# A change to a kernel

A Trainium2 kernel in raw Bass for eight cores. Each change is traced through the code before it is run; then its result is given, and at the end why.

## The inputs

From the reference program:

~~~python
kernel_name = 'mk_xattn_ffn_d1_seqx_r2_7c7620'
~~~

The reference program's inputs, by name, type and shape, before any split over the cores:

~~~text
x: float32 [4, 2048, 512]
ctx_1024: float32 [4, 77, 512]
fside_Bx16xSxS2_0: float32 [4, 16, 2048, 77]
L0_xattn_wq_w: float32 [512, 512]
L0_xattn_wk_w: float32 [512, 512]
L0_xattn_wv_w: float32 [512, 512]
L0_xattn_proj_w: float32 [512, 512]
L0_xattn_proj_b: float32 [512]
L0_ffn_w_fc: float32 [2048, 512]
L0_ffn_b_fc: float32 [2048]
L0_ffn_w_proj: float32 [512, 2048]
L0_ffn_b_proj: float32 [512]
~~~

## The kernel

This version passes the check below. Parts that the changes do not touch are left out, as marked.

~~~python
from contextlib import ExitStack
import numpy as np
import concourse.bass as bass
from concourse import mybir
ALU = mybir.AluOpType
ACT = mybir.ActivationFunctionType
AX_X = mybir.AxisListType.X
F32 = mybir.dt.float32
F32R = mybir.dt.float32r
BF16 = mybir.dt.bfloat16
I32 = mybir.dt.int32
CORES = 8
P = 128
# ... lines 14 to 20 left out
def at_least(eng, sem, value):
    if value > 0:
        eng.wait_ge(sem, value)
def xattn_ffn(nc, x, ctx_t, bias, wq, wk, wv, wp, proj_b, w_fc, b_fc, w_proj, b_proj, out, b_scratch):
    S, D = x.shape
    KEYS = ctx_t.shape[1]
    F = w_fc.shape[0]
    DC, FC = D // P, F // P
    HD = D // HEADS
    HG = P // HD
    G = HEADS // HG
    GK = HG * KEYS
# ... lines 33 to 36 left out
    PR = -(-HK // NPT)
# ... lines 38 to 44 left out
    TILES = S // P
    QT = 4
    NB, XB = F // BLOCK, D // BLOCK
    B_FC, B_PROJ, B_OUT, BS = 0, F // D, F // D + 1, F // D + 2
    BR = BS * D // P
    WCH = F // D
    WCHUNKS = 2 * (F // (WCH * P))
    assert TILES == 2 * QT and G == 4 and WCH == 4 and HG * HD == P and WCHUNKS == 8
    stack = ExitStack()
    with stack:
# ... lines 55 to 63 left out
        ident_bf = sb("ident_bf", [P, P], BF16)
        wq_hi = sb("wq_hi", [P, DC, D], F32R)
        wq_lo = sb("wq_lo", [P, DC, D], F32R)
        wp_hi = sb("wp_hi", [P, DC, D], F32R)
        wp_lo = sb("wp_lo", [P, DC, D], F32R)
        wfc_t = sb("wfc_t", [P, F // P, DC, P], BF16)
        wpj_t = sb("wpj_t", [P, FC, D], BF16)
# ... lines 71 to 75 left out
        x_all = sb("x_all", [P, TILES, D], F32)
        ones = sb("ones", [P, P], BF16)
        pick = sb("pick", [P, 2, P], BF16)
        b_rows = sb("b_rows", [P, 2, D], BF16)
        ctx_sb = sb("ctx_sb", [P, DC, KEYS], F32)
        v_rows = sb("v_rows", [P, HH, 2, VD], F32)
        bias_in = sb("bias_in", [P, 2, SC], F32)
        xn = sb("xn", [P, QT, D], F32)
        xn_hi = sb("xn_hi", [P, DC, QT * P], F32R)
        xn_lo = sb("xn_lo", [P, DC, QT * P], F32R)
        q_hi = sb("q_hi", [P, 2, G, QT * P], F32R)
        q_lo_first = sb("q_lo_first", [P, G, QT, P], F32R)
        prob = sb("prob", [P, 2, SC], F32)
        o_rows = sb("o_rows", [P, D], F32)
# ... lines 90 to 100 left out
        hid = sb("hid", [P, 2, F], F32)
        hq = sb("hq", [P, 2, F], BF16)
# ... lines 103 to 116 left out
        wk_raw, wv_raw = raw_fc[:, 0:DC, :], raw_fc[:, DC:, :]
# ... lines 118 to 122 left out
        hq_t = prob[:].rearrange("p a b -> p (a b)")[:, 0:F].bitcast(BF16).rearrange("p (s c n) -> p s c n", s=2, c=FC)
        xn2 = xn[:, 0:2, :]
        hid_slot = [hid[:, 0, :], hid[:, 1, :], pairs[:, 0:F]]
        xq = xn[:, 2, :].bitcast(BF16).rearrange("p (s d) -> p s d", s=2)
        xq_t = xn[:, 3, :].bitcast(BF16).rearrange("p (s c n) -> p s c n", s=2, c=DC)
        psum = stack.enter_context(nc.psum_tensor("psum", [P, 8 * 512], F32))
        banks = psum[:].rearrange("p (b n) -> p b n", b=8)
        bank = [banks[:, b, :] for b in range(8)]
        TP_BANKS, AV_BANK, TO_BANK, PJ_BANK = (5, 4), 6, 4, 5
# ... lines 132 to 138 stand in the diff
        ident_zero, ident_ready, zeroed = sem("ident_zero"), sem("ident_ready"), sem("zeroed")
        x_loaded = [sem(f"x_loaded{t}") for t in range(TILES)]
        wq_loaded = [sem(f"wq_loaded{i}") for i in range(2)]
        wk_loaded, wv_loaded, wp_loaded = sem("wk_loaded"), sem("wv_loaded"), sem("wp_loaded")
        ctx_loaded, b_loaded = sem("ctx_loaded"), sem("b_loaded")
        b_hi_ready, b_rest_ready, b_mid_ready = sem("b_hi_ready"), sem("b_rest_ready"), sem("b_mid_ready")
        ones_ready, pick_zeroed = sem("ones_ready"), sem("pick_zeroed")
        b_lo_ready, b_stored, b_rows_ready = sem("b_lo_ready"), sem("b_stored"), sem("b_rows_ready")
# ... lines 147 to 159 left out
        x2_ready = sem("x2_ready")
# ... lines 161 to 164 left out
        ln2_stats, ln2_moments, ln2_ve, ln2_rstd = sem("ln2_stats"), sem("ln2_moments"), sem("ln2_ve"), sem("ln2_rstd")
        ln2_scales = sem("ln2_scales")
        xn2_ready, x_amax, x_exp, x_mag = sem("xn2_ready"), sem("x_amax"), sem("x_exp"), sem("x_mag")
        x_sum_pool = sem("x_sum_pool")
        x_sum, xq_ready, t3_done, xq_t_ready = sem("x_sum"), sem("xq_ready"), sem("t3_done"), sem("xq_t_ready")
        u_done, gelu_ready = sem("u_done"), sem("gelu_ready")
        h_amax, h_exp, h_mag, h_sum = sem("h_amax"), sem("h_exp"), sem("h_mag"), sem("h_sum")
        hq_ready, t4_done, hq_t_ready = sem("hq_ready"), sem("t4_done"), sem("hq_t_ready")
# ... lines 173 to 181 stand in the diff
            first = U_PAIRS[(2 * t + hf) % 3][0]
            return banks[:, first:first + 2, :].rearrange("p b n -> p (b n)")
        def u_bank(t, k):
            return bank[U_PAIRS[(2 * t + k // 2) % 3][k % 2]]
        runs = []
        for c in range(NPT):
            i = STARTS[c] if c == 0 else STARTS[c - 1] + PR
            while i < STARTS[c] + PR:
# ... lines 190 to 195 left out
        def _(sp):
            def load_x(t):
                sp.dma_start(x_all[:, t, :], x[t * P:(t + 1) * P, :]).then_inc(x_loaded[t], 16)
            def load_weight(dst, src, loaded):
                sp.dma_start(dst, src.rearrange("(r p) d -> p r d", p=P)).then_inc(loaded, 16)
            def load_b(src, first, n):
                rows = slice(first * (D // P), (first + n) * (D // P))
                sp.dma_start(b_raw[rows], src.rearrange("(r n) -> r n", n=P)).then_inc(b_loaded, 16)
            def place_b():
# ... lines 205 to 208 left out
                slots = [(k, 0, B_FC + k) for k in range(F // D)] + [(0, 1, B_PROJ), (1, 1, B_OUT)]
                for i, side, k in slots:
                    sp.dma_start(b_rows[i * HD:i * HD + 3, side, :], b_scratch[:, k * D:(k + 1) * D]).then_inc(b_rows_ready, 16)
            def load_bias(t):
                at_least(sp, biased, 2 * (t - 1))
                sp.dma_start(bias_in[:, t % 2, :], bias[t * P:(t + 1) * P, :]).then_inc(bias_loaded[t % 2], 16)
            def load_chunk(c, hf):
                at_least(sp, wchunk_q, 2 * (c - 2) + hf + 1)
                half = slice(hf * (F // 2), (hf + 1) * (F // 2))
                if c < WCHUNKS // 2:
                    first = (c * WCH + hf * (WCH // 2)) * P
                    src = w_fc[first:first + F // D // 2 * P, :].rearrange("(r p) d -> p r d", p=P)
                    dst = hid[:, c % 2, half].rearrange("p (r d) -> p r d", r=WCH // 2)
                else:
                    r = c - WCHUNKS // 2
                    src, dst = w_proj[r * P:(r + 1) * P, half], hid[:, c % 2, half]
                sp.dma_start(dst, src).then_inc(wchunk_loaded[c % 2][hf], 16)
            def transpose_chunk(c, hf):
                sp.wait_ge(wchunk_q, 2 * c + hf + 1)
                if c < WCHUNKS // 2:
                    sp.wait_ge(v_done, 1)
                    first = c * WCH + hf * (WCH // 2)
                    dst = wfc_t[:, first:first + WCH // 2].rearrange("p r k m -> p (r k) m")
                else:
                    sp.wait_ge(wp_lo_ready, 1)
                    r = c - WCHUNKS // 2
                    dst = wpj_t[:, hf * (FC // 2):(hf + 1) * (FC // 2), r * P:(r + 1) * P]
                sp.dma_start_transpose(dst, hq[:, c % 2, hf * (F // 2):(hf + 1) * (F // 2)]
                                       ).then_inc(wchunk_out[c % 2][hf], 16)
            def place_values():
                sp.wait_ge(v_rows_ready, 1)
# ... lines 240 to 258 stand in the diff
            load_bias(1)
            load_chunk(1, 0)
            load_chunk(1, 1)
# ... lines 262 to 275 stand in the diff
                    sp.wait_ge(hq_ready, 4 * t + 2 * hf + 2)
                    sp.dma_start_transpose(hq_t[:, t % 2, hf * (FC // 2):(hf + 1) * (FC // 2), :],
                                           hq[:, t % 2, hf * (F // 2):(hf + 1) * (F // 2)]
                                           ).then_inc(hq_t_landed[t % 2][hf], 16)
            def store(t):
                sp.wait_ge(y_ready, t + 1)
                sp.dma_start(out[t * P:(t + 1) * P, :], x_all[:, t, :]).then_inc(y_stored, 16)
            sp.wait_ge(t2_done, G * TILES)
# ... lines 284 to 291 left out
        def _(pool):
# ... lines 293 to 296 left out
            nc.gpsimd.memset(ident_bf[:], 0.0).then_inc(ident_zero, 1)
            pool.wait_ge(ident_zero, 2)
            for m in (ident, ident_bf):
                nc.gpsimd.affine_select(out=m[:], in_=m[:], compare_op=ALU.not_equal, fill=1.0, base=0,
                                        pattern=[[-1, P]], channel_multiplier=1).then_inc(ident_ready, 1)
            def rstd1(pair):
                tiles = slice(pair * 2, (pair + 1) * 2)
                pool.wait_ge(ln1_moments, (pair + 1) * 2)
                nc.gpsimd.tensor_tensor(ve1[:, tiles], mv1[:, tiles, 1], eps[:], ALU.add).then_inc(ln1_ve, 1)
                pool.wait_ge(ln1_ve, pair + 1)
                nc.gpsimd.tensor_tensor(rs1[:, tiles], ve1[:, tiles], neg_half[:], ALU.pow).then_inc(ln1_rstd, 1)
# ... lines 308 to 311 left out
            def quantize_weights(c):
                pool.wait_ge(wchunk_mag, c + 1)
                for hf in range(2):
                    half = slice(hf * (F // 2), (hf + 1) * (F // 2))
                    w = by_block(hid[:, c % 2, half], NB // 2)
                    magic = spread(hmag[:, c % 2, hf * (NB // 2):(hf + 1) * (NB // 2)], NB // 2, BLOCK)
                    nc.gpsimd.tensor_tensor(w, w, magic, ALU.add).then_inc(wchunk_sum, 1)
                    at_least(pool, wchunk_out[c % 2][hf], 16 * (c // 2))
                    pool.wait_ge(wchunk_sum, 2 * c + hf + 1)
                    nc.gpsimd.tensor_tensor(by_block(hq[:, c % 2, half], NB // 2), w, magic,
                                            ALU.subtract).then_inc(wchunk_q, 1)
# ... lines 323 to 331 left out
            def rstd2(t):
                col = slice(t, t + 1)
# ... lines 334 to 340 left out
            def quantize_x(t):
                if t < DVE_X:
                    pool.wait_ge(x_sum, t + 1)
                else:
                    rows = by_block(xn2[:, t % 2, :], XB)
                    pool.wait_ge(x_mag, t + 1)
                    nc.gpsimd.tensor_tensor(rows, rows, spread(xmag[:, t % 2, :], XB, BLOCK), ALU.add).then_inc(x_sum_pool, 1)
                    pool.wait_ge(x_sum_pool, t - DVE_X + 1)
                at_least(pool, t3_done, t - 1)
                nc.gpsimd.tensor_tensor(by_block(xq[:, t % 2, :], XB), by_block(xn2[:, t % 2, :], XB),
                                        spread(xmag[:, t % 2, :], XB, BLOCK), ALU.subtract).then_inc(xq_ready, 1)
# ... lines 352 to 361 left out
            for side in range(2):
                nc.gpsimd.memset(pick[side * HD:side * HD + 3, side, :], 1.0).then_inc(ones_ready, 1)
            split_b()
            rstd1(2)
            rstd1(3)
            place_values()
            quantize_weights(0)
            pool.wait_ge(wp_hi_ready, 1)
# ... lines 370 to 381 stand in the diff
                else:
                    pool.wait_ge(wchunk_out[t][hf], 16 * (WCHUNKS // 2))
                for k in (2 * hf, 2 * hf + 1):
                    pool.wait_ge(h_sum, 4 * t + k + 1)
                    part = slice(k * D, (k + 1) * D)
                    nc.gpsimd.tensor_tensor(by_block(hq[:, t % 2, part], XB), by_block(hid_slot[t % 3][:, part], XB),
                                            spread(hmag[:, t % 2, k * XB:(k + 1) * XB], XB, BLOCK),
                                            ALU.subtract).then_inc(hq_ready, 1)
            quantize_hidden(0, 0)
            for t in range(1, TILES):
# ... lines 392 to 398 stand in the diff
        @block.scalar
        def _(act):
            def evacuate_xn(t):
                act.wait_ge(t1_done, t + 1)
                at_least(act, q_done, t // QT * G)
                cols = slice(t % QT * P, (t % QT + 1) * P)
                nc.scalar.copy(xn_hi[:, :, cols], bank[T1_BANKS[t]].rearrange("p (c n) -> p c n", c=DC)
                               ).then_inc(xn_hi_ready, 1)
            def evacuate_q(half, g, b):
                act.wait_ge(q_done, half * G + g + 1)
                nc.scalar.copy(q_hi[:, half, g, :], bank[b]).then_inc(q_hi_ready, 1)
            def exponentials(t, first, groups):
                for g in range(first, first + groups):
                    act.wait_ge(max_ready, 2 * t + g // 2 + 1)
                    for h in range(g * HG, (g + 1) * HG):
                        part = prob[:, t % 2, h * KEYS:(h + 1) * KEYS]
                        last = nc.scalar.activation(part, part, ACT.Exp, bias=nmx[:, t % 2, h:h + 1])
                    last.then_inc(exp_ready, 1)
            def evacuate_probs(t, g):
                if g == 0:
                    at_least(act, av_done, 2 * t)
                act.wait_ge(t2_done, G * t + g + 1)
                pieces = PIECES[g % 2]
                nc.scalar.copy(prob_t[0:PR, g // 2, pieces[0]:pieces[-1] + 1, :].rearrange("p c n -> p (c n)"),
                               bank[TP_BANKS[g % 2]][0:PR, 0:len(pieces) * P]).then_inc(prob_t_ready, 1)
            def evacuate_o(t):
                act.wait_ge(to_done, t + 1)
                at_least(act, pj_done, t)
                nc.scalar.copy(o_hi[:].rearrange("p a b -> p (a b)"), bank[TO_BANK]).then_inc(o_hi_ready, 1)
            def normalize2(t):
                act.wait_ge(ln2_scales, t + 1)
                at_least(act, xq_ready, t - 1)
                nc.scalar.activation(xn2[:, t % 2, :], x_all[:, t, :], ACT.Identity, bias=nmr2[:, t:t + 1],
                                     scale=rs2[:, t:t + 1]).then_inc(xn2_ready, 1)
            def evacuate_xq(t):
# ... lines 434 to 440 stand in the diff
            def evacuate_hq(t, hf):
                act.wait_ge(t4_done, hf + 1)
                at_least(act, d_done, t - 1)
                nc.scalar.copy(hq_t[:, t % 2, hf * (FC // 2):(hf + 1) * (FC // 2), :].rearrange("p a b -> p (a b)"),
                               bank[T4_BANKS[hf]].bitcast(BF16)).then_inc(hq_t_ready, 1)
            def upper_wq(i):
                part = slice(i * (D // 2), (i + 1) * (D // 2))
                act.wait_ge(wq_loaded[i], 16)
                nc.scalar.copy(wq_hi[:, :, part], wq_raw[:, :, part]).then_inc(wq_hi_ready, 1)
            for t in range(QT):
# ... lines 451 to 454 left out
            for h in range(HG):
                rows = slice(h * HD, (h + 1) * HD)
                nc.scalar.mul(keys_hi[rows, :, h * KEYS:(h + 1) * KEYS],
                              bank[K_BANK][rows, 0:GK].rearrange("p (g k) -> p g k", g=G),
# ... lines 459 to 464 left out
            nc.scalar.copy(v_rows[0:KEYS, :, :, 0:HD], bank[V_BANK][0:KEYS, :].rearrange("k (f h d) -> k h f d", f=2, h=HH)
# ... lines 466 to 470 left out
            for t in range(QT, TILES):
# ... lines 472 to 474 left out
            for t in range(TILES):
                last, more = t == TILES - 1, t + 1 < TILES
# ... lines 477 to 480 left out
                elif t == 1:
                    exponentials(t, 3, 1)
                elif last:
                    gelu(0, 0)
                    gelu(0, 1)
                evacuate_probs(t, 2)
                if last:
                    gelu(0, 2)
                evacuate_probs(t, 3)
                if last:
                    gelu(0, 3)
                if more:
# ... lines 493 to 516 stand in the diff
                if t + 1 < TILES:
                    evacuate_xq(t + 1)
                gelu(t, 2)
                gelu(t, 3)
            for hf in range(2):
                evacuate_hq(TILES - 1, hf)
        @block.vector
        def _(dve):
            def moments1(pair):
                tiles = (2 * pair, 2 * pair + 1)
                for t in tiles:
                    dve.wait_ge(x_loaded[t], 16)
                    nc.vector.bn_stats(st1[:, t, :], x_all[:, t, :]).then_inc(ln1_stats, 1)
                for t in tiles:
                    dve.wait_ge(ln1_stats, t + 1)
                    nc.vector.bn_aggr(mv1[:, t, :], st1[:, t, :]).then_inc(ln1_moments, 1)
            def normalize1(t):
                dve.wait_ge(ln1_rstd, t // 2 + 1)
                at_least(dve, t1_done, t - QT + 1)
                nc.vector.tensor_scalar(xn[:, t % QT, :], x_all[:, t, :], mv1[:, t, 0:1], rs1[:, t:t + 1],
                                        ALU.subtract, ALU.mult).then_inc(xn_ready, 1)
            def lower_xn(t):
                cols = slice(t % QT * P, (t % QT + 1) * P)
                dve.wait_ge(xn_hi_ready, t + 1)
                nc.vector.tensor_tensor(xn_lo[:, :, cols], bank[T1_BANKS[t]].rearrange("p (c n) -> p c n", c=DC),
                                        xn_hi[:, :, cols].bitcast(F32), ALU.subtract).then_inc(xn_lo_ready, 1)
            def lower_wq(i):
                part = slice(i * (D // 2), (i + 1) * (D // 2))
# ... lines 545 to 547 left out
            def lower_q(half, g, b):
                dve.wait_ge(q_hi_ready, half * G + g + 1)
                nc.vector.tensor_tensor(q_lo[half][:, g], bank[b].rearrange("p (t n) -> p t n", n=P),
                                        q_hi[:, half, g, :].bitcast(F32).rearrange("p (t n) -> p t n", n=P),
                                        ALU.subtract).then_inc(q_lo_ready, 1)
            def bias_added(t, hf):
                cols = slice(hf * HH * KEYS, (hf + 1) * HH * KEYS)
                dve.wait_ge(bias_loaded[t % 2], 16 * (t // 2 + 1))
                dve.wait_ge(s_done, 2 * t + hf + 1)
                at_least(dve, t2_done, G * (t - 1))
# ... lines 558 to 561 left out
            def maxima(t, hf):
                cols = slice(hf * HH * KEYS, (hf + 1) * HH * KEYS)
# ... lines 564 to 567 left out
            def normalize_o(t):
                dve.wait_ge(av_done, 2 * t + 2)
                sums = rz[:].rearrange("p (b h) -> p b h", b=2)
                nc.vector.reciprocal(sums, av[:, :, :, HD]).then_inc(rz_ready, 1)
                dve.wait_ge(rz_ready, t + 1)
                at_least(dve, to_done, t)
                if t == 0:
                    dve.wait_ge(b_stored, 16)
                nc.vector.tensor_tensor(o_rows[:].rearrange("p (b h d) -> p b h d", b=2, h=HH), av[:, :, :, 0:HD],
                                        sums.unsqueeze(3).to_broadcast([P, 2, HH, HD]), ALU.mult).then_inc(o_ready, 1)
            def lower_o(t):
                dve.wait_ge(o_hi_ready, t + 1)
                nc.vector.tensor_tensor(o_lo[:].rearrange("p a b -> p (a b)"), bank[TO_BANK],
                                        o_hi[:].rearrange("p a b -> p (a b)").bitcast(F32),
                                        ALU.subtract).then_inc(o_lo_ready, 1)
            def residual(t):
                dve.wait_ge(pj_done, t + 1)
                nc.vector.tensor_tensor(x_all[:, t, :], bank[PJ_BANK], x_all[:, t, :], ALU.add).then_inc(x2_ready, 1)
            def weight_maxima(c, hf):
                half = slice(hf * (F // 2), (hf + 1) * (F // 2))
                dve.wait_ge(wchunk_loaded[c % 2][hf], 16 * (c // 2 + 1))
                nc.vector.tensor_reduce(ham[:, hf * (NB // 2):(hf + 1) * (NB // 2)], by_block(hid[:, c % 2, half], NB // 2),
                                        AX_X, ALU.max, apply_absolute_value=True).then_inc(wchunk_amax, 1)
            def scale_weights(c):
                dve.wait_ge(wchunk_amax, 2 * c + 2)
                nc.vector.tensor_scalar(hexp, ham[:].bitcast(I32), EXPONENT, None,
                                        ALU.bitwise_and).then_inc(wchunk_exp, 1)
                dve.wait_ge(wchunk_exp, c + 1)
                at_least(dve, wchunk_q, 2 * (c - 1))
                nc.vector.tensor_scalar(hmag[:, c % 2, :], ham[:], TINY, MAGIC,
                                        ALU.max, ALU.mult).then_inc(wchunk_mag, 1)
            def stats2(t):
                dve.wait_ge(x2_ready, t + 1)
# ... lines 601 to 606 left out
            def maxima_x(t):
                dve.wait_ge(xn2_ready, t + 1)
                nc.vector.tensor_reduce(x_maxima(t), by_block(xn2[:, t % 2, :], XB), AX_X, ALU.max,
                                        apply_absolute_value=True).then_inc(x_amax, 1)
            def exponents_x(t):
                dve.wait_ge(x_amax, t + 1)
                bits = x_maxima(t).bitcast(I32)
                nc.vector.tensor_scalar(bits, bits, EXPONENT, None, ALU.bitwise_and).then_inc(x_exp, 1)
            def constants_x(t):
                dve.wait_ge(x_exp, t + 1)
                nc.vector.tensor_scalar(xmag[:, t % 2, :], x_maxima(t), TINY, MAGIC, ALU.max,
                                        ALU.mult).then_inc(x_mag, 1)
            def sums_x(t):
                dve.wait_ge(x_mag, t + 1)
                rows = by_block(xn2[:, t % 2, :], XB)
                nc.vector.tensor_tensor(rows, rows, spread(xmag[:, t % 2, :], XB, BLOCK), ALU.add).then_inc(x_sum, 1)
            def h_maxima(t, hf):
                half = slice(hf * (NB // 2), (hf + 1) * (NB // 2))
                return ham[:, half] if t < AM_FIRST else ham_late[:, half]
            def maxima_h(t, hf):
# ... lines 627 to 636 stand in the diff
                at_least(dve, hq_ready, 4 * (t - 2) + 2 * hf + 2)
                nc.vector.tensor_scalar(hmag[:, t % 2, hf * (NB // 2):(hf + 1) * (NB // 2)], h_maxima(t, hf), TINY, MAGIC,
                                        ALU.max, ALU.mult).then_inc(h_mag, 1)
            def sums_h(t, k):
                dve.wait_ge(h_mag, 2 * t + k // 2 + 1)
# ... lines 642 to 651 stand in the diff
            for pair in range(QT // 2):
                moments1(pair)
            for t in range(QT):
                normalize1(t)
            for t in range(QT):
                lower_xn(t)
            lower_wq(0)
            for pair in range(QT // 2, QT):
# ... lines 660 to 662 left out
            for h in range(HG):
                rows, cols = slice(h * HD, (h + 1) * HD), slice(h * KEYS, (h + 1) * KEYS)
                dve.wait_ge(keys_hi_ready, h + 1)
                nc.vector.scalar_tensor_tensor(keys_lo[rows, :, cols],
                                               bank[K_BANK][rows, 0:GK].rearrange("p (g k) -> p g k", g=G),
# ... lines 668 to 671 left out
            for t in range(QT, TILES):
# ... lines 673 to 675 left out
            for hf in range(2):
                weight_maxima(0, hf)
            lower_q(0, 2, 2)
            scale_weights(0)
            lower_q(0, 3, 3)
            lower_xn(QT)
            lower_xn(QT + 1)
            bias_added(0, 1)
# ... lines 684 to 691 stand in the diff
                    maxima(t + 1, 0)
                    bias_added(t + 1, 1)
# ... lines 694 to 758 stand in the diff
        def _(pe):
            def transpose_xn(t):
                pe.wait_ge(xn_ready, t + 1)
                for c in range(DC):
                    last = nc.tensor.transpose(bank[T1_BANKS[t]][:, c * P:(c + 1) * P], xn[:, t % QT, c * P:(c + 1) * P], ident[:])
                last.then_inc(t1_done, 1)
            def queries(half, g, b):
                pe.wait_ge(xn_hi_ready, (half + 1) * QT)
                if half == 0:
                    pe.wait_ge(xn_lo_ready, g + 1)
                out_rows = slice(g * P, (g + 1) * P)
                for c in range(DC):
                    nc.tensor.matmul(bank[b], wq_hi[:, c, out_rows], xn_hi[:, c, :], start=c == 0, stop=False)
                pe.wait_ge(xn_lo_ready, (half + 1) * QT)
                for c in range(DC):
                    nc.tensor.matmul(bank[b], wq_hi[:, c, out_rows], xn_lo[:, c, :], start=False, stop=False)
                if half == 0:
                    pe.wait_ge(wq_lo_ready, g * 2 // G + 1)
                for c in range(DC):
                    last = nc.tensor.matmul(bank[b], wq_lo[:, c, out_rows], xn_hi[:, c, :], start=False, stop=c == DC - 1)
                last.then_inc(q_done, 1)
            def scores(t, hf):
                half, i = t // QT, t % QT
                rows = slice(i * P, (i + 1) * P)
                at_least(pe, biased, 2 * (t - 1) + hf + 1)
                pe.wait_ge(q_lo_ready, 2 * G if half else 2 * hf + 2 if t == 0 else G if t < 3 else G + 2)
                for g in (2 * hf, 2 * hf + 1):
                    dst = bank[g][:, 0:GK]
                    nc.tensor.matmul(dst, q_hi[:, half, g, rows], keys_hi[:, g, :], start=True, stop=False)
                    nc.tensor.matmul(dst, q_hi[:, half, g, rows], keys_lo[:, g, :], start=False, stop=False)
                    last = nc.tensor.matmul(dst, q_lo[half][:, g, i], keys_hi[:, g, :], start=False, stop=True)
                last.then_inc(s_done, 1)
            def transpose_probs(t, g):
                pe.wait_ge(exp_ready, G * t + g + 1)
                if g == 0:
                    at_least(pe, x2_ready, t - 1)
                elif g == 1:
                    at_least(pe, o_lo_ready, t)
                else:
                    pe.wait_ge(prob_t_ready, G * t + g - 1)
                for i, c in enumerate(PIECES[g % 2]):
                    first = g // 2 * HK + STARTS[c]
                    last = nc.tensor.transpose(bank[TP_BANKS[g % 2]][0:PR, i * P:(i + 1) * P],
                                               prob[:, t % 2, first:first + PR], ident[:])
                last.then_inc(t2_done, 1)
            def products(t, g):
                if g == 0:
                    at_least(pe, o_ready, t)
                pe.wait_ge(prob_t_ready, G * t + g + 1)
                for c in PIECES[g % 2]:
                    heads = slice(FIRST_HEAD[c] * VD, (FIRST_HEAD[c] + HEADS_IN[c]) * VD)
                    last = nc.tensor.matmul(bank[AV_BANK + g // 2][:, heads], prob_t[0:PR, g // 2, c, :],
                                            vals[0:PR, c, 0:HEADS_IN[c], g // 2, :],
                                            start=c == 0, stop=c == NPT - 1, skip_group_check=True)
                if g % 2:
                    last.then_inc(av_done, 1)
            def transpose_o(t):
                pe.wait_ge(o_ready, t + 1)
                for g in range(G):
                    last = nc.tensor.transpose(bank[TO_BANK][:, g * P:(g + 1) * P], o_rows[:, g * P:(g + 1) * P], ident[:])
                last.then_inc(to_done, 1)
            def project_upper(t):
                pe.wait_ge(o_hi_ready, t + 1)
                at_least(pe, x2_ready, t)
                nc.tensor.matmul(bank[PJ_BANK], pick[:, 0, :], b_rows[:, 1, :], start=True, stop=False)
                for g in range(G):
                    nc.tensor.matmul(bank[PJ_BANK], o_hi[:, g, :], wp_hi[:, g, :], start=False, stop=False)
                    nc.tensor.matmul(bank[PJ_BANK], o_hi[:, g, :], wp_lo[:, g, :], start=False, stop=False)
            def project_lower(t):
                pe.wait_ge(o_lo_ready, t + 1)
                for g in range(G):
                    last = nc.tensor.matmul(bank[PJ_BANK], o_lo[:, g, :], wp_hi[:, g, :], start=False, stop=g == G - 1)
                last.then_inc(pj_done, 1)
# ... lines 832 to 845 stand in the diff
            def hidden(t, k):
                for c in range(DC):
                    last = nc.tensor.matmul(u_bank(t, k), xq_t[:, t % 2, c, :], wfc_t[:, k * WCH:(k + 1) * WCH, c, :],
                                            start=False, stop=c == DC - 1)
                last.then_inc(u_done, 1)
            def transpose_hq(t, hf):
                pe.wait_ge(hq_ready, 4 * t + 2 * hf + 2)
                for i in range(FC // 2):
                    m = hf * (FC // 2) + i
                    last = nc.tensor.transpose(bank[T4_BANKS[hf]].bitcast(BF16)[:, i * P:(i + 1) * P],
                                               hq[:, t % 2, m * P:(m + 1) * P], ident_bf[:])
                last.then_inc(t4_done, 1)
            def second_product(t, hf):
# ... lines 859 to 862 left out
                if hf == 0:
                    at_least(pe, y_ready, t if t < TILES - 2 else TILES - 2 if t == TILES - 1 else 0)
                    nc.tensor.matmul(bank[D_BANKS[t]], pick[:, 1, :], b_rows[:, 1, :], start=True, stop=False)
                if t < TILES - 1:
                    pe.wait_ge(hq_t_landed[t % 2][hf], 16 * (t // 2 + 1))
                else:
                    pe.wait_ge(hq_t_ready, hf + 1)
                for c in range(hf * (FC // 2), (hf + 1) * (FC // 2)):
                    last = nc.tensor.matmul(bank[D_BANKS[t]], hq_t[:, t % 2, c, :], wpj_t[:, c, :],
                                            start=False, stop=c == FC - 1)
                if hf == 1:
                    last.then_inc(d_done, 1)
# ... lines 875 to 880 stand in the diff
                for c in range(DC):
# ... lines 882 to 889 stand in the diff
            pe.wait_ge(wv_loaded, 16)
            for c in range(DC):
                last = nc.tensor.matmul(bank[V_BANK][0:KEYS, :], ctx_sb[:, c, :], wv_raw[:, c, :],
                                        start=c == 0, stop=c == DC - 1)
            last.then_inc(v_done, 1)
            pe.wait_ge(keys_lo_ready, HG)
            scores(0, 0)
# ... lines 897 to 900 left out
            transpose_xn(QT)
            transpose_xn(QT + 1)
            pe.wait_ge(v_rows_ready, 1)
            transpose_xn(QT + 2)
            transpose_xn(QT + 3)
            scores(0, 1)
            scores(1, 0)
            pe.wait_ge(xn_lo_ready, QT + 2)
            transpose_probs(0, 0)
            transpose_probs(0, 1)
# ... lines 911 to 916 stand in the diff
                if t == 0:
                    pe.wait_ge(vals_placed, 16 * len(runs[0::2]))
                    pe.wait_ge(vals_placed_pool, 16 * len(runs[1::2]))
                    pe.wait_ge(xn_lo_ready, TILES)
                elif t + 1 < TILES:
                    scores(t + 1, 1)
                    transpose_probs(t, 1)
                else:
                    pe.wait_ge(biased, 2 * TILES)
# ... lines 926 to 933 stand in the diff
                    transpose_probs(t, 1)
                    hidden(0, 2)
                    hidden(0, 3)
                products(t, 0)
                if t == 0:
                    products(t, 1)
                transpose_probs(t, 2)
                transpose_probs(t, 3)
                if t >= 1:
                    products(t, 1)
                products(t, 2)
# ... lines 945 to 952 stand in the diff
                    pe.wait_ge(wp_lo_ready, 1)
                    pe.wait_ge(b_rows_ready, 6 * 16)
# ... lines 955 to 967 stand in the diff
                if t == 1:
                    project_upper(TILES - 1)
# ... lines 970 to 975 stand in the diff
                    pe.wait_ge(xq_t_ready, t + 2)
                if t >= 2:
                    second_product(t - 2, 0)
                    second_product(t - 2, 1)
            pe.wait_ge(h_sum, 4 * (TILES - 1))
            second_product(TILES - 2, 0)
            transpose_hq(TILES - 1, 0)
# ... lines 983 to 994 left out
def kernel(x, ctx_1024, fside_Bx16xSxS2_0, L0_xattn_wq_w, L0_xattn_wk_w, L0_xattn_wv_w, L0_xattn_proj_w,
# ... lines 996 to 1001 left out
    whole = {"wq": np.asarray(L0_xattn_wq_w).T, "wk": np.asarray(L0_xattn_wk_w).T,
             "wv": np.asarray(L0_xattn_wv_w).T, "wp": np.asarray(L0_xattn_proj_w).T,
             "proj_b": L0_xattn_proj_b, "w_fc": L0_ffn_w_fc, "b_fc": L0_ffn_b_fc,
             "w_proj": L0_ffn_w_proj, "b_proj": L0_ffn_b_proj}
    whole = {name: np.ascontiguousarray(a) for name, a in whole.items()}
    maps = []
    for core in range(CORES):
        b, part = core // parts, slice(core % parts * rows, (core % parts + 1) * rows)
        maps.append({"x": np.ascontiguousarray(x[b, part]), "ctx_t": np.ascontiguousarray(ctx[b].T),
                     "bias": np.ascontiguousarray(bias[b, :, part].transpose(1, 0, 2).reshape(rows, -1)), **whole})
    order = ["x", "ctx_t", "bias", "wq", "wk", "wv", "wp", "proj_b", "w_fc", "b_fc", "w_proj", "b_proj"]
# ... lines 1013 to 1015 left out
~~~

## The check

Each version is built for the chip and then run in the instruction-level simulator with its race detector on. The run must end, and the outputs must be finite and agree with the reference within bounds. A version can fail by a data race, a semaphore race, a deadlock, NaN or inf, wrong values, a read of memory that it has not written, or a refusal by the build. The simulator fills memory that was never written with NaN and refuses most reads of bytes that still belong to an earlier tile.

## Change 1, to the kernel above

~~~diff
--- before.py
+++ after.py
@@ -132,7 +132,9 @@
         K_BANK, V_BANK = 4, 6
         T1_BANKS = (0, 1, 2, 3, 4, 5, 6, 7)
         U_PAIRS, AM_BANK = ((0, 1), (2, 3), (6, 7)), 5
-        T3_BANKS, D_BANKS, T4_BANKS = (0,) + (4,) * (TILES - 1), (4,) * (TILES - 2) + (2, 4), (3, 0)
+        D_BANKS, T4_BANKS = (4,) * (TILES - 2) + (2, 4), (3, 0)
+        T3_BANKS = (0, 0, 4) + (AM_BANK,) * (TILES - 3)
+        T3_COLS = slice(D // 2, D // 2 + D)
         ham_late = bank[AM_BANK][:, 0:NB]
         xam_late = bank[AM_BANK][:, NB:NB + XB]
         av = banks[:, AV_BANK:AV_BANK + 2, 0:2 * GV].rearrange("p b (h v) -> p b h v", v=VD)
@@ -173,9 +175,10 @@
         hq_t_landed = [[sem(f"hq_t_landed{i}_{hf}") for hf in range(2)] for i in range(2)]
         d_done, y_ready, y_stored = sem("d_done"), sem("y_ready"), sem("y_stored")
         Q_AT = {1: (0, 1), 2: (2, 3)}
-        WQ_AT = {1: (2,), 2: (3, 4), 3: (5,), 4: (6,), 5: (7,)}
-        NORM_AT = {4: (0,), 5: (1,)}
-        PREP_AT = {6: (0, 1), 7: (2,)}
+        WQ_AT = {0: 2, 1: 3, 2: 4, 3: 5, 4: 6, 5: 7}
+        NORM_AT = {3: 0, 4: 1, 5: 2, 6: 3}
+        PREP_AT = {4: 0, 5: 1, 6: 2, 7: 3}
+        T3_AT = {5: 0, 6: 1}
         WARM_UP = 48
         DVE_X, AM_FIRST = 3, 2
         def u_pair(t, hf):
@@ -240,19 +243,19 @@
                 sp.wait_ge(zeroed, 7)
                 for c, r, k, n, h, slot in runs[0::2]:
                     sp.dma_start(vals[r:r + n, c, slot], v_rows[k:k + n, h]).then_inc(vals_placed, 16)
-            load_weight(ctx_sb[:], ctx_t, ctx_loaded)
-            load_weight(wk_raw, wk, wk_loaded)
             for t in range(QT):
                 load_x(t)
+            load_weight(ctx_sb[:], ctx_t, ctx_loaded)
+            load_b(b_fc, B_FC, F // D)
+            load_b(proj_b, B_PROJ, 1)
+            load_b(b_proj, B_OUT, 1)
+            load_weight(wk_raw, wk, wk_loaded)
             for i in range(2):
                 part = slice(i * (D // 2), (i + 1) * (D // 2))
                 load_weight(wq_raw[:, :, part], wq[:, part], wq_loaded[i])
-            load_weight(wv_raw, wv, wv_loaded)
-            load_b(b_fc, B_FC, F // D)
-            load_b(proj_b, B_PROJ, 1)
-            load_b(b_proj, B_OUT, 1)
             for t in range(QT, TILES):
                 load_x(t)
+            load_weight(wv_raw, wv, wv_loaded)
             load_bias(0)
             load_chunk(0, 0)
             load_chunk(0, 1)
@@ -262,14 +265,13 @@
             load_weight(wp_raw, wp, wp_loaded)
             place_values()
             place_b()
-            load_bias(2)
             for c in range(WCHUNKS):
                 for hf in range(2):
                     if c + 2 < WCHUNKS:
                         load_chunk(c + 2, hf)
                     transpose_chunk(c, hf)
-                if c + 3 < TILES:
-                    load_bias(c + 3)
+                if c + 2 < TILES:
+                    load_bias(c + 2)
             def transpose_hidden(t):
                 at_least(sp, d_done, t - 1)
                 for hf in range(2):
@@ -370,12 +372,12 @@
             nc.gpsimd.tensor_tensor(wp_lo[:], wp_raw, wp_hi[:].bitcast(F32), ALU.subtract).then_inc(wp_lo_ready, 1)
             quantize_weights(1)
             for t in range(TILES):
-                for s in PREP_AT.get(t, ()):
-                    quantize_x(s)
-                for c in WQ_AT.get(t, ()):
-                    quantize_weights(c)
                 if t >= 2:
                     rstd2(t - 2)
+                if t in PREP_AT:
+                    quantize_x(PREP_AT[t])
+                if t in WQ_AT:
+                    quantize_weights(WQ_AT[t])
             def quantize_hidden(t, hf):
                 if t >= 2:
                     pool.wait_ge(hq_t_landed[t % 2][hf], 16 * (t // 2))
@@ -392,7 +394,7 @@
                 quantize_hidden(t - 1, 1)
                 if t <= 2:
                     rstd2(TILES - 3 + t)
-                if t + 2 < TILES:
+                if 2 <= t < TILES - 2:
                     quantize_x(t + 2)
                 quantize_hidden(t, 0)
             quantize_hidden(TILES - 1, 1)
@@ -434,7 +436,7 @@
                 act.wait_ge(t3_done, t + 1)
                 at_least(act, u_done, 4 * (t - 1))
                 nc.scalar.copy(xq_t[:, t % 2].rearrange("p a b -> p (a b)"),
-                               bank[T3_BANKS[t]].bitcast(BF16)[:, 0:D]).then_inc(xq_t_ready, 1)
+                               bank[T3_BANKS[t]].bitcast(BF16)[:, T3_COLS]).then_inc(xq_t_ready, 1)
             def gelu(t, k):
                 act.wait_ge(u_done, 4 * t + k + 1)
                 nc.scalar.activation(u_bank(t, k), u_bank(t, k), ACT.Gelu).then_inc(gelu_ready, 1)
@@ -493,24 +495,22 @@
                     exponentials(t + 1, 0, 2)
                 for g in Q_AT.get(t, ()):
                     evacuate_q(1, g, g % 2)
-                if last:
-                    evacuate_xq(1)
                 if t == 0:
                     evacuate_o(t)
                 if more:
                     exponentials(t + 1, 2, 1)
-                for s in NORM_AT.get(t, ()):
-                    normalize2(s)
-                if t == TILES - 2:
-                    evacuate_xq(0)
+                if t in T3_AT:
+                    evacuate_xq(T3_AT[t])
+                if t in NORM_AT and t < TILES - 3:
+                    normalize2(NORM_AT[t])
                 if t >= 1:
                     evacuate_o(t)
                 if 1 <= t < TILES - 1:
                     exponentials(t + 1, 3, 1)
-                if t == TILES - 2:
-                    normalize2(2)
+                if t in NORM_AT and t >= TILES - 3:
+                    normalize2(NORM_AT[t])
             for t in range(1, TILES):
-                if t + 2 < TILES:
+                if 2 <= t < TILES - 2:
                     normalize2(t + 2)
                 gelu(t, 0)
                 gelu(t, 1)
@@ -627,10 +627,11 @@
                 dve.wait_ge(gelu_ready, 4 * t + 2 * hf + 2)
                 nc.vector.tensor_reduce(h_maxima(t, hf), by_block(u_pair(t, hf), NB // 2), AX_X, ALU.max,
                                         apply_absolute_value=True).then_inc(h_amax, 1)
-            def constants_h(t, hf):
+            def exponents_h(t, hf):
                 dve.wait_ge(h_amax, 2 * t + hf + 1)
                 bits = h_maxima(t, hf).bitcast(I32)
                 nc.vector.tensor_scalar(bits, bits, EXPONENT, None, ALU.bitwise_and).then_inc(h_exp, 1)
+            def constants_h(t, hf):
                 dve.wait_ge(h_exp, 2 * t + hf + 1)
                 if t < 2:
                     dve.wait_ge(wchunk_q, 2 * (WCHUNKS - 1 + t))
@@ -642,10 +643,6 @@
                 at_least(dve, hq_ready, 4 * (t - 2))
                 nc.vector.tensor_tensor(by_block(hid_slot[t % 3][:, k * D:(k + 1) * D], XB), by_block(u_bank(t, k), XB),
                                         spread(hmag[:, t % 2, k * XB:(k + 1) * XB], XB, BLOCK), ALU.add).then_inc(h_sum, 1)
-            def sums_half(t, hf):
-                constants_h(t, hf)
-                sums_h(t, 2 * hf)
-                sums_h(t, 2 * hf + 1)
             def result(t):
                 dve.wait_ge(d_done, t + 1)
                 nc.vector.tensor_tensor(x_all[:, t, :], bank[D_BANKS[t]], x_all[:, t, :], ALU.add).then_inc(y_ready, 1)
@@ -684,8 +681,12 @@
             lower_xn(QT + 2)
             maxima(0, 1)
             lower_xn(QT + 3)
+            weight_maxima(1, 0)
+            weight_maxima(1, 1)
+            scale_weights(1)
             for t in range(TILES):
-                if t + 1 < TILES:
+                last = t == TILES - 1
+                if not last:
                     bias_added(t + 1, 0)
                     if t >= 2:
                         stats2(t - 2)
@@ -694,65 +695,66 @@
                     if t >= 2:
                         moments2(t - 2)
                     maxima(t + 1, 1)
-                    if t == 0:
-                        weight_maxima(1, 0)
-                        normalize_o(t)
-                        weight_maxima(1, 1)
-                        scale_weights(1)
-                else:
+                elif last:
                     stats2(t - 2)
                     moments2(t - 2)
-                tiles = PREP_AT.get(t, ())
-                for step in (maxima_x, exponents_x, constants_x, sums_x):
-                    for s in tiles[:1]:
-                        step(s)
-                if t == TILES - 1:
+                if t in PREP_AT:
+                    s = PREP_AT[t]
+                    maxima_x(s)
+                    exponents_x(s)
+                    constants_x(s)
+                    if s < DVE_X:
+                        sums_x(s)
+                if last:
                     maxima_h(0, 0)
-                *early, late = WQ_AT.get(t, (None,))
-                for c in early:
-                    weight_maxima(c, 0)
-                    weight_maxima(c, 1)
-                    scale_weights(c)
-                if late and not early:
-                    weight_maxima(late, 0)
-                if t >= 1:
-                    normalize_o(t)
-                if late:
-                    if early:
-                        weight_maxima(late, 0)
-                    weight_maxima(late, 1)
-                if late:
-                    scale_weights(late)
+                    exponents_h(0, 0)
+                    constants_h(0, 0)
+                    sums_h(0, 0)
+                    sums_h(0, 1)
+                if t in WQ_AT:
+                    weight_maxima(WQ_AT[t], 0)
+                normalize_o(t)
+                if t in WQ_AT:
+                    weight_maxima(WQ_AT[t], 1)
+                    scale_weights(WQ_AT[t])
                 for g in Q_AT.get(t, ()):
                     lower_q(1, g, g % 2)
-                if t == TILES - 1:
-                    sums_half(0, 0)
+                if last:
+                    maxima_h(0, 1)
+                    exponents_h(0, 1)
+                    constants_h(0, 1)
+                    sums_h(0, 2)
+                    sums_h(0, 3)
                 if t >= 1:
                     residual(t - 1)
                 lower_o(t)
-                if t == TILES - 1:
-                    maxima_h(0, 1)
-                    sums_half(0, 1)
-                for step in (maxima_x, exponents_x, constants_x, sums_x):
-                    for s in tiles[1:]:
-                        step(s)
             stats2(TILES - 2)
             moments2(TILES - 2)
             for t in range(1, TILES):
+                prep = 2 <= t < TILES - 2
                 if t >= 3:
                     result(t - 3)
-                if t + 2 < TILES:
+                if prep:
                     maxima_x(t + 2)
                     exponents_x(t + 2)
+                maxima_h(t, 0)
+                if prep:
                     constants_x(t + 2)
-                maxima_h(t, 0)
-                sums_half(t, 0)
+                exponents_h(t, 0)
+                constants_h(t, 0)
+                sums_h(t, 0)
                 if t == 1:
+                    sums_h(t, 1)
                     residual(TILES - 1)
                     stats2(TILES - 1)
                     moments2(TILES - 1)
                 maxima_h(t, 1)
-                sums_half(t, 1)
+                if t > 1:
+                    sums_h(t, 1)
+                exponents_h(t, 1)
+                constants_h(t, 1)
+                sums_h(t, 2)
+                sums_h(t, 3)
             for t in range(TILES - 3, TILES):
                 result(t)
         @block.tensor
@@ -832,14 +834,15 @@
             def transpose_xq(t):
                 pe.wait_ge(xq_ready, t + 1)
                 at_least(pe, xq_t_ready, t)
-                at_least(pe, y_ready, t - 3)
+                if T3_BANKS[t] == PJ_BANK:
+                    pe.wait_ge(x2_ready, TILES)
+                dst = bank[T3_BANKS[t]].bitcast(BF16)[:, T3_COLS]
                 for c in range(DC):
-                    last = nc.tensor.transpose(bank[T3_BANKS[t]].bitcast(BF16)[:, c * P:(c + 1) * P],
-                                               xq[:, t % 2, c * P:(c + 1) * P], ident_bf[:])
+                    last = nc.tensor.transpose(dst[:, c * P:(c + 1) * P], xq[:, t % 2, c * P:(c + 1) * P], ident_bf[:])
                 last.then_inc(t3_done, 1)
-            def start_hidden(t):
-                at_least(pe, h_sum, 4 * (t - 1) + 2)
-                for k in range(4):
+            def start_hidden(t, halves):
+                at_least(pe, h_sum, 4 * (t - 1) + 2 * max(halves))
+                for k in range(2 * min(halves), 2 * max(halves) + 2):
                     rows = slice(k * HD, (k + 1) * HD)
                     nc.tensor.matmul(u_bank(t, k), ones[rows, :], b_rows[rows, 0, :], start=True, stop=False,
                                      tile_position=(k * HD, 0))
@@ -875,6 +878,8 @@
             pe.wait_ge(ident_ready, 2)
             for i in range(WARM_UP):
                 nc.tensor.transpose(bank[V_BANK].bitcast(BF16)[:, 0:P], ident_bf[:], ident_bf[:])
+            for t in range(QT):
+                transpose_xn(t)
             pe.wait_ge(ctx_loaded, 16)
             pe.wait_ge(wk_loaded, 16)
             for g in range(G):
@@ -882,8 +887,6 @@
                     last = nc.tensor.matmul(bank[K_BANK][:, g * KEYS:(g + 1) * KEYS], wk_raw[:, c, g * P:(g + 1) * P],
                                             ctx_sb[:, c, :], start=c == 0, stop=c == DC - 1)
             last.then_inc(k_done, 1)
-            for t in range(QT):
-                transpose_xn(t)
             pe.wait_ge(wq_hi_ready, 1)
             queries(0, 0, 0)
             queries(0, 1, 1)
@@ -911,6 +914,8 @@
             scores(1, 1)
             for t in range(TILES):
                 if t >= 1:
+                    if t == TILES - 2:
+                        pe.wait_ge(xq_t_ready, 1)
                     if t + 1 < TILES:
                         scores(t + 1, 0)
                         transpose_probs(t, 0)
@@ -926,8 +931,8 @@
                     for i in range(2):
                         for hf in range(2):
                             pe.wait_ge(wchunk_out[i][hf], 16 * (WCHUNKS // 4))
-                    pe.wait_ge(xq_t_ready, 1)
-                    start_hidden(0)
+                    pe.wait_ge(xq_t_ready, 2)
+                    start_hidden(0, (0, 1))
                     hidden(0, 0)
                     transpose_probs(t, 0)
                     hidden(0, 1)
@@ -945,8 +950,8 @@
                 products(t, 3)
                 if t + 1 < TILES:
                     pe.wait_ge(biased, 2 * (t + 2))
-                else:
-                    transpose_xq(1)
+                if t in T3_AT:
+                    transpose_xq(T3_AT[t])
                 for g in Q_AT.get(t, ()):
                     queries(1, g, g % 2)
                 if t >= 1:
@@ -955,13 +960,9 @@
                     pe.wait_ge(ones_ready, 3)
                     project_upper(t - 1)
                     project_lower(t - 1)
-                if t == TILES - 2:
-                    transpose_xq(0)
-                elif t == TILES - 1:
-                    pe.wait_ge(xq_t_ready, 2)
                 transpose_o(t)
             for t in range(1, TILES):
-                start_hidden(t)
+                start_hidden(t, (0,) if t <= 2 else (0, 1))
                 pe.wait_ge(xq_t_ready, t + 1)
                 hidden(t, 0)
                 hidden(t, 1)
@@ -970,6 +971,8 @@
                     project_lower(TILES - 1)
                 if t + 1 < TILES:
                     transpose_xq(t + 1)
+                if t <= 2:
+                    start_hidden(t, (1,))
                 hidden(t, 2)
                 hidden(t, 3)
                 if t + 1 < TILES:
~~~

### Trace

1. The diff, in order:
   - `T3_BANKS` becomes (0,0,4,5,5,5,5,5) for eight tiles, with columns `T3_COLS`. `WQ_AT`, `NORM_AT`, `PREP_AT` and `T3_AT` become one item per trip.
   - SP: `load_x`, `load_b` and `load_weight` are reordered, and `load_bias` moves one chunk earlier in index.
   - Pool: `rstd2` goes ahead of `quantize_x` and `quantize_weights`; tail `quantize_x` runs for t=2..5.
   - ACT: `evacuate_xq` and `normalize2` move; the source becomes `T3_COLS`.
   - DVE: `constants_h` is split, and the weight, prep and sum calls are reordered.
   - PE: `transpose_xq` drops the `y_ready` wait and gains `x2_ready`; `start_hidden` takes halves; `transpose_xn` goes ahead of the keys.

2. SP order. Could the bias for a later tile come too late and lock the queue? `load_bias(c + 2)` waits for `biased` >= 2*(c+1).
   - c=0: load_bias(2) needs `biased` 2, from tile 0, before the DVE loop. Tile 2's bias is used in DVE trip 1.
   - c=4: load_bias(6) needs 10, from `bias_added(4,1)` in DVE trip 3; chunk 4's quantization comes from trip 2, and chunk 6 is loaded before this wait.
   - c=5: load_bias(7) needs 12, from DVE trip 4, and is used in trip 6.

   No cycle appears. The `b_raw` declaration is left out; the retained `b_stored` wait in `normalize_o` still guards `o_rows`.

3. Weight chunks. DVE now does chunk 1 before the loop and chunks 2..7 in trips 0..5. Pool does chunks 0 and 1 ahead of its loop, then 2..7. `load_chunk(7)` needs `wchunk_q` 2*5+hf+1, from Pool trip 3, and DVE wants it in trip 5. `constants_h(0,·)` waits for `wchunk_q` 14 and `constants_h(1,·)` for 16, both reached by Pool trip 5. Closed.

4. Second-norm preparation.
   - `normalize2(0)` runs in ACT trip 3; its statistics come from DVE trip 2 and `rstd2(0)` from Pool trip 2.
   - DVE trip 4 then runs `maxima_x(0)` to `sums_x(0)`, and Pool trip 4 runs `quantize_x(0)`.
   - `normalize2(2)` at the end of ACT trip 5 waits for `xq_ready` 1 (Pool trip 4); `normalize2(3)` in trip 6 waits for 2 (Pool trip 5).
   - Tile 3 skips `sums_x` since s < 3 fails, and Pool's branch adds it, with `x_sum_pool` 3-3+1 = 1.
   - In the tail, tiles 4..7 follow the Pool branch.

   Every tile is prepared once; counts agree.

5. Bank 0 for tiles 0 and 1. Can `scores` overwrite an unread transpose? PE trip 5 waits for `biased` 2*7 = 14, so tile 6's scores have been read, then writes `transpose_xq(0)`. At trip 6, `pe.wait_ge(xq_t_ready, 1)` precedes `scores(7,0)`. `transpose_xq(1)` follows `biased` 16. In trip 7, `xq_t_ready` 2 precedes `start_hidden(0, (0, 1))`. These orders hold.

6. Bank 4 for tile 2. PE tail trip 1 runs `project_lower(7)`, which waits for `o_lo_ready` 8, so ACT and DVE have finished with TO_BANK. The next D product there comes after `xq_t_ready` 3, which `hidden(2,0)` requires. Closed.

7. Split `start_hidden`.
   - t=1: half 0 uses banks 6,7; the last reader was `normalize_o(7)`, covered by `transpose_o(7)`. Half 1 uses banks 0,1 and waits for `h_sum` 2, which covers the sums of u(0,0) and u(0,1).
   - t=2: half 0 uses 2,3 with `h_sum` 4; half 1 uses 6,7 with `h_sum` 6.
   - t=3: both halves use 0..3 and wait for 8+2 = 10.

   DVE increments `h_sum` in order k=0..3. For t>1 `maxima_h(t,1)` precedes `sums_h(t,1)`; PE reaches `hidden(t,3)` without needing that sum, so there is no cycle.

8. Bank 5 for tiles 3..7. The retained lines are `ham_late = bank[AM_BANK][:, 0:NB]` and, from t=2, `h_maxima` returning `ham_late[:, half]`. `T3_COLS` is D//2 to D//2+D in bf16 elements. The assertions give HG*HD = 128, and four 32-row starts at `k * HD`; DC is 4 because a D-wide row fills a bank, so D=512. The transpose then fills fp32 columns 128..383 of bank 5. By intent the maxima sit in lower columns, and bytes do not overlap provided NB+XB <= 128 (`BLOCK` is left out).

9. Question: does anything keep ACT's read of bank 5 apart from DVE's write of it? The first trip is t=2.
   - ACT runs gelu(2,0), gelu(2,1), then `evacuate_xq(3)`, a copy out of bank 5 on all partitions. It waits for `t3_done` 4 and `u_done` 8.
   - DVE runs `maxima_h(2,0)` with `dve.wait_ge(gelu_ready, 4 * t + 2 * hf + 2)`, value 10, reached by gelu(2,1), then writes bank 5. `exponents_h(2,0)` reads and writes it, and `constants_h` reads it.
   - The same gelu(2,1) that releases DVE is the instruction just before ACT's copy. No wait on `xq_t_ready` stands on DVE, and none on `h_amax`, `h_exp` or `h_mag` stands in `evacuate_xq`.

   The two engines may therefore be in bank 5, same quadrants, together. The Trainium skill's PSUM page states that any two engines on one bank and quadrant collide, disjoint columns included, and that ACT against DVE is among the measured pairs.

10. Does PE close or repeat it? `transpose_xq(3)` follows `hidden(2,1)` and waits for `xq_ready` 4 (Pool trip 7), `xq_t_ready` 3 and `x2_ready` 8, the last from `residual(7)` in DVE tail trip 1. None of these is an increment after `maxima_h(2,0)` or its successors. So PE's write of bank 5 is also unordered with DVE's maxima. `x2_ready` settles only the projection. At t=3 the same pattern recurs with `transpose_xq(4)`, `evacuate_xq(4)` and `maxima_h(3,0)`. The old bank 4 had no maxima in it.

11. Could Pool order it indirectly? For tile 3, `quantize_x(3)` now runs in the main loop, before any tail maximum. For tile 4, `quantize_x(4)` depends on `x_mag` 5, before `maxima_h(3,0)`. Neither direction is covered.

12. Weighing: deadlock, value and unwritten-memory suspicions closed on the printed lines. What remains is shared bank 5 between `evacuate_xq`/`transpose_xq` and the late maxima from t=2, with a missing order that does not depend on the schedule. The forecast is a PSUM bank conflict reported as a data race; the doubt is whether the detector treats disjoint columns of one bank as conflicting.

Verdict before the run: it fails with a data race (chance of passing: 27 in 100).

### Result

The version failed with a data race.

~~~text
PsumBankConflict: PSUM bank conflict (core 0): DVE WRITE(psum) and the earlier PE WRITE(psum) both use PSUM bank 5, partitions 0-31, and nothing orders them: the earlier instruction is PE instruction #654 and engine DVE is only synchronized with PE instructions through #640.
Prior Instruction I-2476 :  PE Matmult out=[dt.bfloat16@psum_set+5760:[[8192, 128], [1, 128]]] in=[dt.bfloat16@ident_bf_set:[[128, 128], [1, 128]], dt.bfloat16@xn_set+2944:[[4096, 128], [1, 128]]] start_tensor_calc=True stop_tensor_calc=True is_transpose=True tile_size=(128, 128) tile_position=(0, 0)  update:S[t3_done]++1
Current Instruction I-1376 : DVE TensorReduce out=[dt.float32@psum_set+2624:[[4096, 128], [1, 16]]] in=[dt.float32@xn_set:[[2048, 128], [32, 16], [1, 32]]] op=AluOpType.max axis=AxisListType.X apply_absolute_value=True  update:S[x_amax]++1
~~~

## Trying a fix

Step 10 found PE's bank 5 write unordered with DVE's maxima. PE #654 is `transpose_xq(3)`, piece 3 (`xn_set+2944`, `psum_set+5760`); DVE's `psum_set+2624` is `xam_late`, likely `maxima_x(4)`. T3 needs a bank without maxima: bank 4, whose `y_ready` wait must return.

~~~diff
--- before.py
+++ after.py
@@ -134,5 +134,5 @@
         U_PAIRS, AM_BANK = ((0, 1), (2, 3), (6, 7)), 5
         D_BANKS, T4_BANKS = (4,) * (TILES - 2) + (2, 4), (3, 0)
-        T3_BANKS = (0, 0, 4) + (AM_BANK,) * (TILES - 3)
+        T3_BANKS = (0, 0) + (4,) * (TILES - 2)
         T3_COLS = slice(D // 2, D // 2 + D)
         ham_late = bank[AM_BANK][:, 0:NB]
@@ -835,6 +835,5 @@
                 pe.wait_ge(xq_ready, t + 1)
                 at_least(pe, xq_t_ready, t)
-                if T3_BANKS[t] == PJ_BANK:
-                    pe.wait_ge(x2_ready, TILES)
+                at_least(pe, y_ready, t - 3)
                 dst = bank[T3_BANKS[t]].bitcast(BF16)[:, T3_COLS]
                 for c in range(DC):
~~~

After the last projection PE and ACT leave bank 5 to DVE. In bank 4, `transpose_xq(t)` follows the result of tile t-4 through `y_ready` t-3, and the next D product follows `xq_t_ready`. DVE takes that result first in its trip, from a product of PE's preceding trip, so no cycle forms. A later fault in the reordered tail, hidden by this early stop, remains the main risk. Chance of passing: 82 in 100.

The patched version passed the check.

The pass bears out that moving the transposes out of bank 5 ends the reported conflict. The restored `y_ready` wait serves the new place: it orders DVE's read of the D product in bank 4 before the next transpose writes there. The patched version was not run on a chip. The patch cures the fault. It gives up bank 5 for tiles 3 to 7, brings back the dropped `y_ready` wait and removes the added `x2_ready` wait, which only bank 5 needed; the other reorderings and `T3_COLS` stay, though bank 4 has no maxima for those columns to avoid. Naming `maxima_x(4)` rests on the left-out `x_maxima`, marked as likely.

## Why change 1 failed

The rule is the message's and that of the Trainium skill's PSUM page: two engines need an order between them on one bank and quadrant, even at disjoint columns. Before the change the transposes used banks 0 and 4, away from `AM_BANK`, and `at_least(pe, y_ready, t - 3)` guarded the D products in bank 4. On a chip, the page reports error 1004 and lost writes when such accesses overlap in time.

The trace in hindsight. Steps 8 to 10 decided it: transposes and late maxima share bank 5 without an order. The DVE instruction differs: the trace named `maxima_h(2,0)`, but the message shows the `x_amax` reduce, likely `maxima_x(4)`, which DVE issues earlier in the same trip; `xam_late` was not followed. Step 1, "`load_bias` moves one chunk earlier in index", misleads: each load comes a chunk later, bias 3 after chunk 1 instead of chunk 0. Step 8 left NB+XB open; 2624 − 2560 gives NB = 64 and the 16 columns written give XB = 16, so 80 ≤ 128. The doubt over disjoint columns is settled: the checker counts the bank. Whether `evacuate_xq(3)` against `maxima_h(2,0)` would also be reported was not run; the patched version lacks that sharing.

To carry over. When a tensor moves to another PSUM bank, list every tensor already viewed in that bank. Then check that waits, direct or through other engines, order each pair of accesses by two different engines to one bank and quadrant, even where the columns are disjoint.
